# First version of a raw-Bass fused pre-norm graph-attention kernel: five hand-synchronised engine programs over 8 batches, with hi/lo float32r scores, a four-row softmax ring and a double-buffered residual path

A Trainium2 kernel in raw Bass, reviewed for correctness before it was run.

## The reference

~~~python
import numpy as np
import jax
import jax.numpy as jnp
def _softmax(x, axis=-1):
    return jax.nn.softmax(x, axis=axis)
def _gelu(x):
    return jax.nn.gelu(x, approximate=True)
def _silu(x):
    return jax.nn.silu(x)
def _sigmoid(x):
    return jax.nn.sigmoid(x)
def _layernorm(x, axis=-1, eps=1e-05):
    m = jnp.mean(x, axis=axis, keepdims=True)
    v = jnp.var(x, axis=axis, keepdims=True)
    return (x - m) / jnp.sqrt(v + eps)
def _scatter_add(tgt, idx, src, axis=0):
    return tgt.at[idx].add(src)
def _segment_sum(src, seg, n):
    return jax.ops.segment_sum(src, seg, n)
kernel_name = 'mk_adj_preln_d1_adj_r2_e0acf6'
def setup_inputs(seed: int=0):
    np.random.seed(seed)
    _w = jnp.asarray
    def _rec_inputs():
        import jax
        import jax.numpy as jnp
        _gk = jax.random.key(seed)
        x = -0.0002928 + 1 * jax.random.normal(jax.random.fold_in(_gk, 1), (8, 1024, 256), jnp.float32)
        _w = (1.0 + jnp.arange(1024, dtype=jnp.float32)) ** (-0.5)
        _w = _w / _w.mean()
        _pij = jnp.clip(0.0078125 * _w[:, None] * _w[None, :], 0.0, 1.0)
        _a = jax.random.uniform(jax.random.fold_in(_gk, 2), (1024, 1024)) < _pij
        _af = _a.astype(jnp.float32)
        adj = _af
        return (x, adj)
    x, adj = _rec_inputs()
    def _L0_gnn_setup():
        import jax, jax.numpy as jnp
        import numpy as np
        B, N, D, H = (4, 1024, 256, 8)
        HD = D // H
        key = jax.random.key(seed)
        ks = jax.random.split(key, 10)
        x = jax.random.normal(ks[0], (B, N, D), dtype=jnp.float32)
        adj = (jax.random.uniform(ks[1], (N, N)) < 0.1).astype(jnp.float32)
        s = 1.0 / np.sqrt(D)
        Wq = jax.random.normal(ks[2], (D, D), dtype=jnp.float32) * s
        Wk = jax.random.normal(ks[3], (D, D), dtype=jnp.float32) * s
        Wv = jax.random.normal(ks[4], (D, D), dtype=jnp.float32) * s
        Wo = jax.random.normal(ks[5], (D, D), dtype=jnp.float32) * s
        bq = jnp.zeros((D,), jnp.float32)
        bk = jnp.zeros((D,), jnp.float32)
        bv = jnp.zeros((D,), jnp.float32)
        bo = jnp.zeros((D,), jnp.float32)
        return {'x': x, 'adj': adj, 'Wq': Wq, 'bq': bq, 'Wk': Wk, 'bk': bk, 'Wv': Wv, 'bv': bv, 'Wo': Wo, 'bo': bo}
    _L0_gnn_all = _L0_gnn_setup()
    _L0_gnn_in = {k: v for k, v in _L0_gnn_all.items() if k in ('Wq', 'bq', 'Wk', 'bk', 'Wv', 'bv', 'Wo', 'bo')}
    del _L0_gnn_all
    return {'x': x, 'adj': adj, 'L0_gnn_Wq': _L0_gnn_in['Wq'], 'L0_gnn_bq': _L0_gnn_in['bq'], 'L0_gnn_Wk': _L0_gnn_in['Wk'], 'L0_gnn_bk': _L0_gnn_in['bk'], 'L0_gnn_Wv': _L0_gnn_in['Wv'], 'L0_gnn_bv': _L0_gnn_in['bv'], 'L0_gnn_Wo': _L0_gnn_in['Wo'], 'L0_gnn_bo': _L0_gnn_in['bo']}
def reference(x, adj, L0_gnn_Wq, L0_gnn_bq, L0_gnn_Wk, L0_gnn_bk, L0_gnn_Wv, L0_gnn_bv, L0_gnn_Wo, L0_gnn_bo):
    import jax
    import jax.numpy as jnp
    def _L0_gnn_ref(x, adj, Wq, bq, Wk, bk, Wv, bv, Wo, bo):
        import jax, jax.numpy as jnp
        import numpy as np
        B, N, D, H = (4, 1024, 256, 8)
        HD = D // H
        b, n, d = x.shape
        q = (x @ Wq + bq).reshape(b, n, H, HD)
        k = (x @ Wk + bk).reshape(b, n, H, HD)
        v = (x @ Wv + bv).reshape(b, n, H, HD)
        scores = jnp.einsum('bqhd,bkhd->bhqk', q, k) / jnp.sqrt(jnp.float32(HD))
        scores = scores + (1.0 - adj)[None, None, :, :] * -1000000000.0
        attn = jax.nn.softmax(scores, axis=-1)
        out = jnp.einsum('bhqk,bkhd->bqhd', attn, v).reshape(b, n, d)
        return out @ Wo + bo
    h = jnp.maximum(_layernorm(x, axis=-1), 0.0)
    x = x + _L0_gnn_ref(h, adj, L0_gnn_Wq, L0_gnn_bq, L0_gnn_Wk, L0_gnn_bk, L0_gnn_Wv, L0_gnn_bv, L0_gnn_Wo, L0_gnn_bo)
    return x
_drawn_inputs = setup_inputs
def setup_inputs(seed=0):
    import zlib
    import numpy as np
    out = dict(_drawn_inputs(seed))
    spreads = {'L0_gnn_bq': (0.0, 0.701),
     'L0_gnn_bk': (0.0, 0.8),
     'L0_gnn_bv': (0.0, 0.1),
     'L0_gnn_bo': (0.0, 0.1)}
    factors = {}
    for name, (base, spread) in spreads.items():
        noise = np.random.default_rng([zlib.crc32(name.encode()), seed]).standard_normal(out[name].shape)
        drawn = base * np.exp(spread * noise) if base else spread * noise
        out[name] = jnp.asarray(drawn.astype(out[name].dtype))
    for name, factor in factors.items():
        out[name] = (out[name] * factor).astype(out[name].dtype)
    return out
~~~

## The kernel

A first version; none has passed the check yet.

The kernel computes layernorm, ReLU, masked 8-head attention, the output projection and the residual for 8 batches of 1024 tokens. Each engine runs its own `Fori` over batches, ordered only by monotone semaphores. Queries and keys are split into float32r high and low parts and stacked by DMA on the contraction axis, so one 128-deep matmul gives nearly fp32 scores. Preparation of the next phase or batch, the normaliser transposes and the output projection share one PSUM bank, `ps_side`, in fixed slots between the attention rows.

~~~python
from contextlib import ExitStack
import concourse.bass as bass
from concourse import mybir
F32 = mybir.dt.float32
F32R = mybir.dt.float32r
ALU = mybir.AluOpType
ACT = mybir.ActivationFunctionType
P = 128
BANK = 512
BATCH, TOKENS, DIM, HEADS = 8, 1024, 256, 8
HEAD_DIM = DIM // HEADS
PARTS = P // HEAD_DIM
PHASES = HEADS // PARTS
TILES = TOKENS // P
DCH = DIM // P
CHUNKS = TOKENS // BANK
UNIT_TILES = 2
UNIT_Q = UNIT_TILES * P
UNIT_ROWS = UNIT_TILES * PARTS
UNITS = TILES // UNIT_TILES
ROWS = UNITS * UNIT_ROWS
BATCH_ROWS = PHASES * ROWS
BATCH_UNITS = PHASES * UNITS
RING = 4
EPS = 1e-5
MASKED = 1e9
START_MIN = 3.0e38
QK_STEPS = 2 * CHUNKS
V_STEPS = TILES * P // BANK
HT_STEPS = DCH * CHUNKS
PREP_STEPS = HT_STEPS + QK_STEPS + V_STEPS
BATCH_STEPS = HT_STEPS + 2 * (QK_STEPS + V_STEPS) + BATCH_UNITS + UNITS
STACK_DMAS = 2 * PARTS * PARTS
QK_SLOTS = {0: (0, 0), 1: (0, 1), 2: (1, 0), 3: (1, 1), 4: (2, 0), 5: (2, 1), 8: (3, 0), 9: (3, 1)}
V_SLOTS = ({10: (0, 0), 11: (0, 1), 12: (1, 0), 13: (1, 1)},
           {12: (0, 0), 13: (0, 1), 16: (1, 0), 17: (1, 1)})
HT_SLOTS = {24: 0, 25: 1, 26: 2, 27: 3}
O_SLOTS = {10: (0, 0), 11: (0, 1), 18: (1, 0), 19: (1, 1), 26: (2, 0), 27: (2, 1)}
NORM_ROW = 1
STATS_SLOT = 10
def gnn_kernel(nc, x, adj, Wq, bq, Wk, bk, Wv, bv, Wo, bo, out):
    SCALE = float(HEAD_DIM) ** -0.5
    x_v = x.rearrange("b (t p) d -> b p t d", p=P)
    out_v = out.rearrange("b (t p) d -> b p t d", p=P)
    adj_v = adj.rearrange("(t p) k -> p t k", p=P)
    with ExitStack() as ctx:
        def sb(name, shape, dt=F32):
            return ctx.enter_context(nc.sbuf_tensor(name, shape, dt))
        def pb(name, shape, dt=F32):
            return ctx.enter_context(nc.psum_tensor(name, shape, dt))
        def sem(name):
            return ctx.enter_context(nc.semaphore(name))
        mask = sb("mask", [P, TILES, TOKENS])
        q_stack = [sb(f"q_stack{g}", [P, PARTS, TOKENS], F32R) for g in range(PHASES)]
        k_stack = [sb(f"k_stack{g}", [P, PARTS, TOKENS], F32R) for g in range(PHASES)]
        rows = sb("rows", [P, RING, TOKENS])
        turned_p = sb("turned_p", [P, PARTS, TILES, UNIT_Q])
        hi = [sb(f"{n}_hi", [P, TOKENS], F32R) for n in "qk"]
        lo = [sb(f"{n}_lo", [P, TOKENS], F32R) for n in "qk"]
        ht = sb("ht", [P, DCH, TOKENS])
        xn = sb("xn", [P, TILES, DIM])
        v = [sb(f"v{g}", [P, TILES, P]) for g in range(PHASES)]
        w = {n: sb(f"w{n}", [P, DCH, DIM]) for n in "qkvo"}
        heads_t = [sb("heads_t0", [P, TOKENS]), sb("heads_t1", [P, 2, UNIT_Q])]
        res = sb("res", [P, 2, UNIT_TILES, DIM])
        inv_wide = sb("inv_wide", [P, UNIT_TILES, PARTS, HEAD_DIM])
        inv_t = sb("inv_t", [P, UNIT_Q])
        ident = sb("ident", [P, P])
        bv_row = sb("bv_row", [P, DIM])
        bo_row = sb("bo_row", [P, DIM])
        bias = {n: sb(f"b{n}_col", [P, PHASES]) for n in "qk"}
        row_min = sb("row_min", [P, RING])
        row_sum = sb("row_sum", [P, 2, UNIT_ROWS])
        row_inv = sb("row_inv", [P, UNIT_ROWS])
        stats = sb("stats", [P, TILES, 6])
        mean_var = sb("mean_var", [P, TILES, 2])
        ln = {n: sb(f"ln_{n}", [P, TILES]) for n in ("neg_mean", "var", "power", "rstd", "t0", "t1", "t2")}
        ps_scores = [pb(f"ps_scores{i}", [P, TOKENS]) for i in range(2)]
        ps_turn = [pb(f"ps_turn{i}", [P, PARTS, P]) for i in range(2)]
        ps_heads = pb("ps_heads", [P, BANK])
        ps_side = pb("ps_side", [P, BANK])
        weights_in = sem("weights_in")
        mask_in = sem("mask_in")
        x_in = sem("x_in")
        res_in = sem("res_in")
        stacked = [sem(f"stacked{g}") for g in range(PHASES)]
        out_stored = sem("out_stored")
        weights_ready = sem("weights_ready")
        mask_ready = sem("mask_ready")
        ident_ready = sem("ident_ready")
        stats_done = sem("stats_done")
        moments_done = sem("moments_done")
        ln_chain = sem("ln_chain")
        normed = sem("normed")
        scores_done = sem("scores_done")
        masked = sem("masked")
        exp_done = sem("exp_done")
        turn_a = sem("turn_a")
        turn_b = sem("turn_b")
        copied_a = sem("copied_a")
        copied_b = sem("copied_b")
        heads_done = sem("heads_done")
        inv_done = sem("inv_done")
        inv_spread = sem("inv_spread")
        inv_turned = sem("inv_turned")
        inv_copied = sem("inv_copied")
        heads_normed = sem("heads_normed")
        ht_turned = sem("ht_turned")
        ht_done = sem("ht_done")
        qk_done = sem("qk_done")
        hi_done = sem("hi_done")
        lo_done = sem("lo_done")
        v_done = sem("v_done")
        v_ready = sem("v_ready")
        o_done = sem("o_done")
        res_ready = sem("res_ready")
        out_ready = sem("out_ready")
        def row(b, g, i):
            return b * BATCH_ROWS + (g * ROWS + i)
        def unit(b, g, u):
            return b * BATCH_UNITS + (g * UNITS + u)
        def ahead(g, i, k):
            return g * ROWS + i + k
        def qk_step(b, g, s):
            return b * (2 * QK_STEPS) + (g * QK_STEPS + s)
        def v_step(b, g, s):
            return b * (2 * V_STEPS) + (g * V_STEPS + s)
        order = []
        for g in range(PHASES):
            for i in range(ROWS):
                if i in QK_SLOTS and QK_SLOTS[i][1] == 0:
                    order.append(("qk", g, QK_SLOTS[i][0]))
                if i in V_SLOTS[g] and V_SLOTS[g][i][1] == 0:
                    order.append(("v", g, V_SLOTS[g][i][0]))
                if g == 0 and i in HT_SLOTS:
                    order.append(("ht", g, HT_SLOTS[i]))
                if g == 1 and i in O_SLOTS and O_SLOTS[i][1] == 0:
                    order.append(("o", g, O_SLOTS[i][0]))
                if i % UNIT_ROWS == UNIT_ROWS - 1:
                    order.append(("inv", g, i // UNIT_ROWS))
        order.append(("o", 1, UNITS - 1))
        assert len(order) == BATCH_STEPS
        def batches(eng, body):
            with eng.Fori(0, BATCH - 1) as b:
                body(b, False)
            body(BATCH - 1, True)
        block = ctx.enter_context(nc.Block())
        @block.sync
        def _(sp):
            def load_x(b):
                sp.dma_start(xn[:], x_v[b]).then_inc(x_in, 16)
            def stack(bg, g, rows_before):
                sp.wait_ge(scores_done, rows_before)
                for t, dst, parts in ((0, q_stack[g], (hi[0], lo[0], hi[0], lo[0])),
                                      (1, k_stack[g], (hi[1], hi[1], lo[1], lo[1]))):
                    sp.wait_ge(lo_done, qk_step(bg, g, QK_STEPS - 2 + t) + 1)
                    for r in range(PARTS):
                        for h in range(PARTS):
                            sp.dma_start(dst[r * HEAD_DIM:(r + 1) * HEAD_DIM, h, :].bitcast(F32),
                                         parts[r][h * HEAD_DIM:(h + 1) * HEAD_DIM, :].bitcast(F32)
                                         ).then_inc(stacked[g], 16)
            load_x(0)
            for n, src in zip("qkvo", (Wq, Wk, Wv, Wo)):
                sp.dma_start(w[n][:], src.rearrange("(c p) n -> p c n", p=P)).then_inc(weights_in, 16)
            for n, src in zip("qk", (bq, bk)):
                sp.dma_start(bias[n][:], src.rearrange("(g p) -> p g", p=P), allow_slow_non_contiguous=True).then_inc(weights_in, 16)
            for row_t, src in ((bv_row, bv), (bo_row, bo)):
                sp.dma_start(row_t[:], src.partition_broadcast(P)).then_inc(weights_in, 16)
            sp.dma_start(mask[:], adj_v).then_inc(mask_in, 16)
            stack(0, 0, 0)
            def body(b, last):
                if not last:
                    sp.wait_ge(ht_turned, b * HT_STEPS + HT_STEPS)
                    load_x(b + 1)
                stack(b, 1, row(b, 0, 0))
                def load_res(u):
                    if u >= 2:
                        sp.wait_ge(out_stored, (b * UNITS + (u - 1)) * 16)
                    else:
                        sp.wait_ge(out_stored, (b * UNITS) * 16)
                    sp.dma_start(res[:, u % 2], x_v[b, :, u * UNIT_TILES:(u + 1) * UNIT_TILES, :]
                                 ).then_inc(res_in, 16)
                load_res(0)
                load_res(1)
                if not last:
                    stack(b + 1, 0, row(b, 1, 0))
                for u in range(UNITS):
                    sp.wait_ge(out_ready, b * UNITS + (u + 1))
                    sp.dma_start(out_v[b, :, u * UNIT_TILES:(u + 1) * UNIT_TILES, :], res[:, u % 2]
                                 ).then_inc(out_stored, 16)
                    if u + 2 < UNITS:
                        load_res(u + 2)
            batches(sp, body)
            sp.wait_ge(out_stored, BATCH * UNITS * 16)
        @block.gpsimd
        def _(pool):
            pool.memset(ident[:], 0.0).then_inc(turn_b, RING)
            pool.wait_ge(turn_b, RING)
            pool.affine_select(out=ident[:], in_=ident[:], compare_op=ALU.not_equal, fill=1.0, base=0,
                               pattern=[[-1, P]], channel_multiplier=1).then_inc(ident_ready, 1)
            pool.memset(ln["power"][:], -0.5).then_inc(ln_chain, 1)
            pool.wait_ge(weights_in, 8 * 16)
            LN_STEPS = 7
            def own():
                pool.wait_ge(ident_ready, 1)
            def norm(b):
                base = b * LN_STEPS + 1
                own()
                pool.wait_ge(moments_done, b * TILES + TILES)
                mean, var = mean_var[:, :, 0], mean_var[:, :, 1]
                pool.tensor_scalar(ln["neg_mean"][:], mean, -1.0, None, ALU.mult).then_inc(ln_chain, 1)
                pool.tensor_scalar(ln["var"][:], var, EPS, None, ALU.add).then_inc(ln_chain, 1)
                pool.wait_ge(ln_chain, base + 2)
                pool.tensor_tensor(ln["t0"][:], ln["var"][:], ln["power"][:], ALU.pow).then_inc(ln_chain, 1)
                pool.wait_ge(ln_chain, base + 3)
                pool.tensor_tensor(ln["t1"][:], ln["t0"][:], ln["t0"][:], ALU.mult).then_inc(ln_chain, 1)
                pool.wait_ge(ln_chain, base + 4)
                pool.tensor_tensor(ln["t2"][:], ln["t1"][:], ln["var"][:], ALU.mult).then_inc(ln_chain, 1)
                own()
                pool.wait_ge(ln_chain, base + 5)
                pool.tensor_scalar(ln["t1"][:], ln["t2"][:], -0.5, 1.5, ALU.mult, ALU.add).then_inc(ln_chain, 1)
                pool.wait_ge(ln_chain, base + 6)
                pool.tensor_tensor(ln["rstd"][:], ln["t0"][:], ln["t1"][:], ALU.mult).then_inc(ln_chain, 1)
                own()
                pool.wait_ge(ln_chain, base + 7)
                for t in range(TILES):
                    pool.tensor_scalar(xn[:, t, :], xn[:, t, :], ln["neg_mean"][:, t:t + 1],
                                       ln["rstd"][:, t:t + 1], ALU.add, ALU.mult).then_inc(normed, 1)
            norm(0)
            def body(b, last):
                for g in range(PHASES):
                    for u in range(UNITS):
                        own()
                        pool.wait_ge(inv_done, unit(b, g, u) + 1)
                        pool.wait_ge(inv_turned, unit(b, g, u))
                        pool.tensor_copy(inv_wide[:], row_inv[:].rearrange("p (t h) -> p t h", h=PARTS)
                                         .unsqueeze(3).to_broadcast([P, UNIT_TILES, PARTS, HEAD_DIM])
                                         ).then_inc(inv_spread, 1)
                        if g == 0 and u == 1 and not last:
                            norm(b + 1)
                        if g == 0 and u == 3 or g == 1 and u < UNITS - 1:
                            k = 0 if g == 0 else u + 1
                            pool.wait_ge(res_in, (b * UNITS + (k + 1)) * 16)
                            pool.tensor_tensor(res[:, k % 2], res[:, k % 2],
                                               bo_row[:].unsqueeze(1).to_broadcast([P, UNIT_TILES, DIM]),
                                               ALU.add).then_inc(res_ready, 1)
            batches(pool, body)
        @block.scalar
        def _(act):
            def exp(m, n):
                act.wait_ge(masked, n + 1)
                u, j = m // UNIT_ROWS, m % UNIT_ROWS
                nc.scalar.activation(rows[:, m % RING, :], rows[:, m % RING, :], ACT.Exp,
                                     bias=row_min[:, m % RING:m % RING + 1], scale=-1.0,
                                     accum_out=row_sum[:, u % 2, j:j + 1]).then_inc(exp_done, 1)
            def copy_a(b, g, i):
                act.wait_ge(turn_a, row(b, g, i) + 1)
                t, h = i // PARTS % UNIT_TILES, i % PARTS
                nc.scalar.activation(turned_p[:, h, 0:PARTS, t * P:(t + 1) * P], ps_turn[0][:], ACT.Copy
                                     ).then_inc(copied_a, 1)
            def high_part(b, g, s):
                act.wait_ge(qk_done, qk_step(b, g, s) + 1)
                nc.scalar.activation(hi[s % 2][:, s // 2 * BANK:(s // 2 + 1) * BANK], ps_side[:], ACT.Identity,
                                     bias=bias["qk"[s % 2]][:, g:g + 1]).then_inc(hi_done, 1)
            def copy_ht(b, s):
                act.wait_ge(ht_turned, b * HT_STEPS + (s + 1))
                c, k = s // DCH, s % DCH
                nc.scalar.activation(ht[:, k, c * BANK:(c + 1) * BANK], ps_side[:], ACT.Relu).then_inc(ht_done, 1)
            def copy_inv(b, g, u):
                act.wait_ge(inv_turned, unit(b, g, u) + 1)
                act.wait_ge(heads_normed, unit(b, g, u))
                nc.scalar.activation(inv_t[:], ps_side[:, 0:UNIT_Q], ACT.Copy).then_inc(inv_copied, 1)
            act.wait_ge(weights_ready, 2)
            for s in range(HT_STEPS):
                copy_ht(0, s)
            for s in range(QK_STEPS):
                high_part(0, 0, s)
            exp(0, 0)
            def body(b, last):
                for g in range(PHASES):
                    for i in range(ROWS):
                        m = ahead(g, i, 1)
                        if not (last and m >= BATCH_ROWS):
                            exp(m, row(b, 0, m))
                        if i >= 1 and QK_SLOTS.get(i - 1, (0, 0))[1] == 1 and not (last and g == 1):
                            s = QK_SLOTS[i - 1][0]
                            if s == 0:
                                act.wait_ge(stacked[g], (b + 1) * (STACK_DMAS * 16))
                            high_part(*((b, 1) if g == 0 else (b + 1, 0)), s)
                        if g == 0 and i - 1 in HT_SLOTS and not last:
                            copy_ht(b + 1, HT_SLOTS[i - 1])
                        copy_a(b, g, i)
                        if i % UNIT_ROWS == UNIT_ROWS - 1:
                            copy_inv(b, g, i // UNIT_ROWS)
            batches(act, body)
        @block.vector
        def _(dve):
            def mask_row(m, n, qt):
                dve.wait_ge(mask_ready, 1)
                dve.wait_ge(scores_done, n + 1)
                dve.wait_ge(turn_b, n + 1)
                nc.vector.tensor_tensor_reduce(out=rows[:, m % RING, :], in0=ps_scores[m % 2][:],
                                               in1=mask[:, qt, :], scale=1.0, scalar=START_MIN,
                                               op0=ALU.add, op1=ALU.min,
                                               accum_out=row_min[:, m % RING:m % RING + 1]).then_inc(masked, 1)
            def tile_of(m):
                return m % ROWS // PARTS
            def copy_b(b, g, i):
                dve.wait_ge(turn_b, row(b, g, i) + (RING + 1))
                t, h = i // PARTS % UNIT_TILES, i % PARTS
                nc.vector.tensor_copy(turned_p[:, h, PARTS:TILES, t * P:(t + 1) * P], ps_turn[1][:]
                                      ).then_inc(copied_b, 1)
            def low_part(b, g, s):
                dve.wait_ge(hi_done, qk_step(b, g, s) + 1)
                cols = slice(s // 2 * BANK, (s // 2 + 1) * BANK)
                nc.vector.scalar_tensor_tensor(out=lo[s % 2][:, cols], in0=ps_side[:],
                                               scalar=bias["qk"[s % 2]][:, g:g + 1],
                                               in1=hi[s % 2][:, cols].bitcast(F32),
                                               op0=ALU.add, op1=ALU.subtract).then_inc(lo_done, 1)
            def copy_v(b, g, s):
                dve.wait_ge(v_done, v_step(b, g, s) + 1)
                nc.vector.tensor_tensor(v[g][:, s * PARTS:(s + 1) * PARTS, :],
                                        ps_side[:].rearrange("p (t n) -> p t n", n=P),
                                        bv_row[:, g * P:(g + 1) * P].unsqueeze(1).to_broadcast([P, PARTS, P]),
                                        ALU.add).then_inc(v_ready, 1)
            def moments(b, t):
                if t == 0:
                    dve.wait_ge(x_in, (b + 1) * 16)
                nc.vector.bn_stats(stats[:, t, :], xn[:, t, :]).then_inc(stats_done, 1)
                dve.wait_ge(x_in, 16)
                dve.wait_ge(stats_done, b * TILES + (t + 1))
                nc.vector.bn_aggr(mean_var[:, t, :], stats[:, t, :]).then_inc(moments_done, 1)
            def invert(b, g, u):
                dve.wait_ge(exp_done, (unit(b, g, u) + 1) * UNIT_ROWS)
                dve.wait_ge(inv_spread, unit(b, g, u))
                nc.vector.reciprocal(row_inv[:], row_sum[:, u % 2, :]).then_inc(inv_done, 1)
            def norm_heads(b, g, u):
                dve.wait_ge(inv_copied, unit(b, g, u) + 1)
                dve.wait_ge(heads_done, unit(b, g, u) + 1)
                dst = heads_t[0][:, u * UNIT_Q:(u + 1) * UNIT_Q] if g == 0 else heads_t[1][:, u % 2, :]
                nc.vector.tensor_tensor(dst, ps_heads[:, 0:UNIT_Q], inv_t[:], ALU.mult
                                        ).then_inc(heads_normed, 1)
            def finish(b, u):
                dve.wait_ge(o_done, b * UNITS + (u + 1))
                dve.wait_ge(res_ready, b * UNITS + (u + 1))
                nc.vector.tensor_tensor(res[:, u % 2], ps_side[:].rearrange("p (t d) -> p t d", d=DIM),
                                        res[:, u % 2], ALU.add).then_inc(out_ready, 1)
            for t in range(TILES):
                moments(0, t)
            dve.wait_ge(weights_in, 8 * 16)
            nc.vector.tensor_scalar(w["q"][:], w["q"][:], -SCALE, None, ALU.mult).then_inc(weights_ready, 1)
            nc.vector.tensor_scalar(bias["q"][:], bias["q"][:], -SCALE, None, ALU.mult).then_inc(weights_ready, 1)
            dve.wait_ge(weights_ready, 2)
            for s in range(QK_STEPS):
                low_part(0, 0, s)
            dve.wait_ge(mask_in, 16)
            nc.vector.tensor_scalar(mask[:], mask[:], 1.0, -MASKED, ALU.subtract, ALU.mult).then_inc(mask_ready, 1)
            dve.wait_ge(mask_ready, 1)
            for s in range(V_STEPS):
                copy_v(0, 0, s)
            mask_row(0, 0, 0)
            mask_row(1, 1, 0)
            def body(b, last):
                for g in range(PHASES):
                    for i in range(ROWS):
                        m = ahead(g, i, 2)
                        if not (last and m >= BATCH_ROWS):
                            mask_row(m, row(b, 0, m), tile_of(m))
                        if i >= 1 and QK_SLOTS.get(i - 1, (0, 0))[1] == 1 and not (last and g == 1):
                            low_part(*((b, 1) if g == 0 else (b + 1, 0)), QK_SLOTS[i - 1][0])
                        if V_SLOTS[g].get(i - 1, (0, 0))[1] == 1 and not (last and g == 1):
                            copy_v(*((b, 1) if g == 0 else (b + 1, 0)), V_SLOTS[g][i - 1][0])
                        if g == 1 and O_SLOTS.get(i - 1, (0, 0))[1] == 1:
                            finish(b, O_SLOTS[i - 1][0])
                        if g == 0 and STATS_SLOT <= i < STATS_SLOT + TILES and not last:
                            moments(b + 1, i - STATS_SLOT)
                        copy_b(b, g, i)
                        if i % UNIT_ROWS == UNIT_ROWS - 2:
                            invert(b, g, i // UNIT_ROWS)
                        if i % UNIT_ROWS == NORM_ROW:
                            if i > UNIT_ROWS:
                                norm_heads(b, g, i // UNIT_ROWS - 1)
                            elif g == 1:
                                norm_heads(b, 0, UNITS - 1)
                norm_heads(b, 1, UNITS - 1)
                finish(b, UNITS - 1)
            batches(dve, body)
        @block.tensor
        def _(pe):
            def side_wait(b, what, g, s, last):
                names = [o for o in order if not (last and (o[0] == "ht" or (o[1] == 1 and o[0] in ("qk", "v"))))]
                k = names.index((what, g, s))
                if k == 0:
                    pe.wait_ge(out_ready, b * UNITS)
                    pe.wait_ge(v_ready, v_step(b, 0, V_STEPS - 1) + 1)
                    return
                kind, pg, ps = names[k - 1]
                nb, ng = (b, 1) if pg == 0 else (b + 1, 0)
                if kind == "qk":
                    pe.wait_ge(lo_done, qk_step(nb, ng, ps) + 1)
                elif kind == "v":
                    pe.wait_ge(v_ready, v_step(nb, ng, ps) + 1)
                elif kind == "ht":
                    pe.wait_ge(ht_done, (b + 1) * HT_STEPS + (ps + 1))
                elif kind == "inv":
                    pe.wait_ge(inv_copied, unit(b, pg, ps) + 1)
                else:
                    pe.wait_ge(out_ready, b * UNITS + (ps + 1))
            def scores(m, n, wait_free=True):
                g, i = m // ROWS % PHASES, m % ROWS
                qt, h = i // PARTS, i % PARTS
                if wait_free:
                    pe.wait_ge(masked, n - 1)
                for c in range(CHUNKS):
                    mm = nc.tensor.matmul(ps_scores[m % 2][:, c * BANK:(c + 1) * BANK],
                                          q_stack[g][:, h, qt * P:(qt + 1) * P],
                                          k_stack[g][:, h, c * BANK:(c + 1) * BANK], start=True, stop=True)
                mm.then_inc(scores_done, 1)
            def turn(b, g, i):
                n = row(b, g, i)
                pe.wait_ge(exp_done, n + 1)
                for half, (bank, done, copied) in enumerate(((ps_turn[0], turn_a, copied_a),
                                                            (ps_turn[1], turn_b, copied_b))):
                    pe.wait_ge(copied, n)
                    for k in range(PARTS):
                        kt = half * PARTS + k
                        tr = nc.tensor.transpose(bank[:, k, :], rows[:, i % RING, kt * P:(kt + 1) * P], ident[:])
                    tr.then_inc(done, 1)
            def qk(b, g, s, k):
                n = "qk"[s % 2]
                mm = nc.tensor.matmul(ps_side[:], w[n][:, k, g * P:(g + 1) * P],
                                      ht[:, k, s // 2 * BANK:(s // 2 + 1) * BANK],
                                      start=(k == 0), stop=(k == DCH - 1))
                if k == DCH - 1:
                    mm.then_inc(qk_done, 1)
            def values(g, s, half):
                for t in range(half * 2, half * 2 + 2):
                    tok = slice((s * PARTS + t) * P, (s * PARTS + t + 1) * P)
                    for k in range(DCH):
                        mm = nc.tensor.matmul(ps_side[:, t * P:(t + 1) * P], ht[:, k, tok],
                                              w["v"][:, k, g * P:(g + 1) * P], start=(k == 0), stop=(k == DCH - 1))
                if half == 1:
                    mm.then_inc(v_done, 1)
            def turn_ht(s):
                c, k = s // DCH, s % DCH
                for t in range(PARTS):
                    tr = nc.tensor.transpose(ps_side[:, t * P:(t + 1) * P],
                                             xn[:, c * PARTS + t, k * P:(k + 1) * P], ident[:])
                tr.then_inc(ht_turned, 1)
            def project_out(u, half):
                t = half
                q0 = u * UNIT_Q + t * P
                lhs = (heads_t[0][:, q0:q0 + P], heads_t[1][:, u % 2, t * P:(t + 1) * P])
                for g in range(PHASES):
                    mm = nc.tensor.matmul(ps_side[:, t * DIM:(t + 1) * DIM], lhs[g], w["o"][:, g, :],
                                          start=(g == 0), stop=(g == PHASES - 1))
                if half == 1:
                    mm.then_inc(o_done, 1)
            def turn_inv():
                for t in range(UNIT_TILES):
                    tr = nc.tensor.transpose(ps_side[:, t * P:(t + 1) * P],
                                             inv_wide[:, t].rearrange("p h d -> p (h d)"), ident[:])
                tr.then_inc(inv_turned, 1)
            def heads(g):
                for kt in range(TILES):
                    for h in range(PARTS):
                        mm = nc.tensor.matmul(ps_heads[h * HEAD_DIM:(h + 1) * HEAD_DIM, 0:UNIT_Q],
                                              v[g][:, kt, h * HEAD_DIM:(h + 1) * HEAD_DIM],
                                              turned_p[:, h, kt, :], start=(kt == 0), stop=(kt == TILES - 1))
                mm.then_inc(heads_done, 1)
            pe.wait_ge(ident_ready, 1)
            pe.wait_ge(normed, TILES)
            for s in range(HT_STEPS):
                if s:
                    pe.wait_ge(ht_done, s)
                turn_ht(s)
            pe.wait_ge(weights_ready, 2)
            pe.wait_ge(ht_done, HT_STEPS)
            for s in range(QK_STEPS):
                if s:
                    pe.wait_ge(lo_done, s)
                for k in range(DCH):
                    qk(0, 0, s, k)
            pe.wait_ge(lo_done, QK_STEPS)
            for s in range(V_STEPS):
                if s:
                    pe.wait_ge(v_ready, s)
                values(0, s, 0)
                values(0, s, 1)
            pe.wait_ge(stacked[0], STACK_DMAS * 16)
            scores(0, 0, False)
            scores(1, 1, False)
            scores(2, 2)
            def body(b, last):
                for g in range(PHASES):
                    for i in range(ROWS):
                        turn(b, g, i)
                        m = ahead(g, i, 3)
                        if not (last and m >= BATCH_ROWS):
                            if m % ROWS == 0:
                                pe.wait_ge(stacked[1 - g], (b + (1 + g)) * (STACK_DMAS * 16))
                            scores(m, row(b, 0, m))
                        prepare = not (last and g == 1)
                        ng = 1 - g
                        if i in QK_SLOTS and prepare:
                            s, k = QK_SLOTS[i]
                            if k == 0:
                                side_wait(b, "qk", g, s, last)
                            qk(b, ng, s, k)
                        if i in V_SLOTS[g] and prepare:
                            s, half = V_SLOTS[g][i]
                            if half == 0:
                                side_wait(b, "v", g, s, last)
                            values(ng, s, half)
                        if g == 0 and i in HT_SLOTS and not last:
                            s = HT_SLOTS[i]
                            side_wait(b, "ht", g, s, last)
                            if s == 0:
                                pe.wait_ge(normed, (b + 2) * TILES)
                            turn_ht(s)
                        if g == 1 and i in O_SLOTS:
                            u, half = O_SLOTS[i]
                            if half == 0:
                                side_wait(b, "o", g, u, last)
                                pe.wait_ge(heads_normed, unit(b, 1, u) + 1)
                            project_out(u, half)
                        if i % UNIT_ROWS == UNIT_ROWS - 1:
                            u = i // UNIT_ROWS
                            side_wait(b, "inv", g, u, last)
                            pe.wait_ge(inv_spread, unit(b, g, u) + 1)
                            turn_inv()
                            pe.wait_ge(copied_a, row(b, g, i) + 1)
                            pe.wait_ge(copied_b, row(b, g, i) + 1)
                            pe.wait_ge(heads_normed, unit(b, g, u))
                            heads(g)
                side_wait(b, "o", 1, UNITS - 1, last)
                pe.wait_ge(heads_normed, unit(b, 1, UNITS - 1) + 1)
                project_out(UNITS - 1, 0)
                project_out(UNITS - 1, 1)
            batches(pe, body)
_INS = ["x", "adj", "L0_gnn_Wq", "L0_gnn_bq", "L0_gnn_Wk", "L0_gnn_bk", "L0_gnn_Wv", "L0_gnn_bv",
        "L0_gnn_Wo", "L0_gnn_bo"]
def kernel(**inputs):
    import numpy as _np
    import concourse.bacc as _bacc
    from concourse.bass_utils import run_bass_kernel_spmd as _run
    nc = _bacc.Bacc("TRN2", target_bir_lowering=False, num_devices=1)
    arrays, args = {}, []
    for name in _INS:
        a = _np.ascontiguousarray(inputs[name])
        arrays[f"in_{name}"] = a
        args.append(nc.dram_tensor(f"in_{name}", a.shape, mybir.dt.from_np(a.dtype), kind="ExternalInput").ap())
    args.append(nc.dram_tensor("out_0", (BATCH, TOKENS, DIM), F32, kind="ExternalOutput").ap())
    gnn_kernel(nc, *args)
    r = _run(nc, [arrays], core_ids=[0])
    return r.results[0]["out_0"]
~~~

## The check

The check is the build for the chip, then a run in the instruction-level simulator with its race detector on. The run must end, and the outputs must be finite and agree with the reference within bounds. The ways it can end:

A. it passes
B. a data race: two accesses to the same memory (SBUF, PSUM or DRAM) that nothing orders, a PSUM bank conflict among them
C. a semaphore race: a wait that different increments can meet, or an increment or clear that is not ordered with a wait and can change what the wait sees
D. deadlock or hang: instructions wait on each other for ever, whether the build finds the cycle, the simulator stops, or the run times out
E. NaN or inf turns up in an output or on the way
F. wrong values: finite, but they differ from the reference by more than the check allows
G. a read of memory that was never written or still holds another tile's data, or an access out of bounds
H. the build refuses the kernel: no space, an operand or instruction that the hardware rules do not allow, or a check of the builder such as low-precision accumulation
I. the chip stops the program with an error

## The review, before the run

**Space.** The large SBUF tensors sum to 211,456 bytes per partition and the small ones add under 1 KiB. That is tight but below about 208 KiB. PSUM uses 4 + 2 + 1 + 1 = 8 banks.

**Score ring: safe.**
- `scores` waits `masked >= n - 1`, so the bank of row n-2 has been drained.
- `mask_row` waits `turn_b >= n + 1`. With the initial `then_inc(turn_b, RING)`, this means row n-4 has been transposed.
- The Pool increment of `turn_b` precedes every PE increment through `ident_ready`.
- `row_min` follows the same ring. `row_sum[u % 2]` is protected by DVE order, since `invert(u-2)` precedes the mask of unit u.

**`turned_p`, `ps_turn`, `ps_heads`: safe.** The next unit's copies wait for a transpose that PE issues after `heads(g)`. `heads` waits for both copy counters and `heads_normed`. The four heads write different quadrants, so their `start` flags do not clear each other.

**`ps_side`: safe.** `order` has 14 + 14 = 28 entries, equal to `BATCH_STEPS`. Every entry waits for its predecessor's last reader. `low_part` waits `hi_done`, so ACT and DVE do not read the bank together. No half-finished group straddles an `inv` slot (i = 7, 15, 23, 31). The list filtered for the last batch is consistent.

**Stacks: safe.** 32 DMAs share `stacked[g]`, but every waiter asks for the full `(b+1)*512` or `(b+2)*512`. The next stack on that semaphore starts only afterwards. `hi` and `lo` are rewritten only after that total. `weights_in` (8*16) and `mask_in` are also waited at totals, as is `x_in` at each batch's first tile.

**Layernorm: safe.** `ln_chain` advances 7 per batch from 1. `xn` reloads after `ht_turned` reaches `(b+1)*4`.

**Deadlock.** Walking slot i across engines, PE needs exp(i), mask(i+1) and copies of i-1, all issued at slot i-1. The unit-end chain invert → spread → turn_inv → copy_inv closes. No cycle was found.

**Numerics: sound.** Negated scores plus (1-adj)·1e9, the row minimum and `exp(min - s)` give a stable softmax. Fully masked rows come out uniform, as in the reference.

**Least trusted: `res_in`.** SP issues `load_res(0)` and `load_res(1)` back to back. Both only wait `out_stored >= b*UNITS*16`, and both do `.then_inc(res_in, 16)`. Pool then waits `pool.wait_ge(res_in, (b * UNITS + (k + 1)) * 16)`.

For b = 0 and k = 0 that is 16, while 32 increments can be in flight. The Trainium skill's page "DMA: Bandwidth & Descriptors" says completion is not FIFO per issuing engine. It adds that a wait for 16·(k+1) can pass on a mixture of two DMAs' increments. So 16 can come from the second load, or from eight engines of each, while `res[:, 0]` has not fully landed and Pool is already adding `bo_row` to it.

The later waits are no firmer:
- k = 1 waits for 32. `load_res(2)` needs `out_ready` 1, and that chain includes only `res_ready` 1 and `inv_spread` of unit (1,0). Pool signals that spread before its k = 1 wait.
- Nothing therefore orders the third load after the k = 1 wait. The same holds for k = 2 and `load_res(3)`.
- Only k = 3 waits for everything that can have been issued.

`out_stored` does not have this fault, because each of its waits equals the number of stores issued so far. In practice the loads land long before Pool looks, so the values would probably be right. A detector that works from ordering would still object. One semaphore per `res` slot would close the gap.

**Lesser doubts.** These are builder acceptance of the float32r operands filled through bitcast DMAs, `pow` on Pool, and the memset increment of 4. A detector that treats one queue's DMAs as ordered would let `res_in` through.

Chances: A 0.29, B 0.08, C 0.46, D 0.03, E 0.01, F 0.04, G 0.01, H 0.07, I 0.01.

Forecast: C

## The result

The version failed with a semaphore race.

~~~text
SemaphoreRace: Pool (I-415) waits for semaphore $103 res_in >= 16, which can be met by SP (I-164) (incremented it to 16) and also by SP (I-170) (incremented it to 32): on hardware the wait may pass after either.
~~~

## The repair

A later version passed the same check. Against the failing version:

~~~diff
--- before.py
+++ after.py
@@ -82,7 +82,7 @@
         weights_in = sem("weights_in")
         mask_in = sem("mask_in")
         x_in = sem("x_in")
-        res_in = sem("res_in")
+        res_in = [sem(f"res_in{i}") for i in range(2)]
         stacked = [sem(f"stacked{g}") for g in range(PHASES)]
         out_stored = sem("out_stored")
         weights_ready = sem("weights_ready")
@@ -140,6 +140,8 @@
                     order.append(("inv", g, i // UNIT_ROWS))
         order.append(("o", 1, UNITS - 1))
         assert len(order) == BATCH_STEPS
+        def held(eng, count):
+            return count if isinstance(count, int) else eng.snap(eng.to_reg(count))
         def batches(eng, body):
             with eng.Fori(0, BATCH - 1) as b:
                 body(b, False)
@@ -179,7 +181,7 @@
                     else:
                         sp.wait_ge(out_stored, (b * UNITS) * 16)
                     sp.dma_start(res[:, u % 2], x_v[b, :, u * UNIT_TILES:(u + 1) * UNIT_TILES, :]
-                                 ).then_inc(res_in, 16)
+                                 ).then_inc(res_in[u % 2], 16)
                 load_res(0)
                 load_res(1)
                 if not last:
@@ -205,8 +207,9 @@
                 pool.wait_ge(ident_ready, 1)
             def norm(b):
                 base = b * LN_STEPS + 1
+                count = held(pool, b * TILES + TILES)
                 own()
-                pool.wait_ge(moments_done, b * TILES + TILES)
+                pool.wait_ge(moments_done, count)
                 mean, var = mean_var[:, :, 0], mean_var[:, :, 1]
                 pool.tensor_scalar(ln["neg_mean"][:], mean, -1.0, None, ALU.mult).then_inc(ln_chain, 1)
                 pool.tensor_scalar(ln["var"][:], var, EPS, None, ALU.add).then_inc(ln_chain, 1)
@@ -216,13 +219,15 @@
                 pool.tensor_tensor(ln["t1"][:], ln["t0"][:], ln["t0"][:], ALU.mult).then_inc(ln_chain, 1)
                 pool.wait_ge(ln_chain, base + 4)
                 pool.tensor_tensor(ln["t2"][:], ln["t1"][:], ln["var"][:], ALU.mult).then_inc(ln_chain, 1)
+                count = held(pool, base + 5)
                 own()
-                pool.wait_ge(ln_chain, base + 5)
+                pool.wait_ge(ln_chain, count)
                 pool.tensor_scalar(ln["t1"][:], ln["t2"][:], -0.5, 1.5, ALU.mult, ALU.add).then_inc(ln_chain, 1)
                 pool.wait_ge(ln_chain, base + 6)
                 pool.tensor_tensor(ln["rstd"][:], ln["t0"][:], ln["t1"][:], ALU.mult).then_inc(ln_chain, 1)
+                count = held(pool, base + 7)
                 own()
-                pool.wait_ge(ln_chain, base + 7)
+                pool.wait_ge(ln_chain, count)
                 for t in range(TILES):
                     pool.tensor_scalar(xn[:, t, :], xn[:, t, :], ln["neg_mean"][:, t:t + 1],
                                        ln["rstd"][:, t:t + 1], ALU.add, ALU.mult).then_inc(normed, 1)
@@ -230,9 +235,10 @@
             def body(b, last):
                 for g in range(PHASES):
                     for u in range(UNITS):
+                        made, before = held(pool, unit(b, g, u) + 1), held(pool, unit(b, g, u))
                         own()
-                        pool.wait_ge(inv_done, unit(b, g, u) + 1)
-                        pool.wait_ge(inv_turned, unit(b, g, u))
+                        pool.wait_ge(inv_done, made)
+                        pool.wait_ge(inv_turned, before)
                         pool.tensor_copy(inv_wide[:], row_inv[:].rearrange("p (t h) -> p t h", h=PARTS)
                                          .unsqueeze(3).to_broadcast([P, UNIT_TILES, PARTS, HEAD_DIM])
                                          ).then_inc(inv_spread, 1)
@@ -240,7 +246,7 @@
                             norm(b + 1)
                         if g == 0 and u == 3 or g == 1 and u < UNITS - 1:
                             k = 0 if g == 0 else u + 1
-                            pool.wait_ge(res_in, (b * UNITS + (k + 1)) * 16)
+                            pool.wait_ge(res_in[k % 2], (b * (UNITS // 2) + (k // 2 + 1)) * 16)
                             pool.tensor_tensor(res[:, k % 2], res[:, k % 2],
                                                bo_row[:].unsqueeze(1).to_broadcast([P, UNIT_TILES, DIM]),
                                                ALU.add).then_inc(res_ready, 1)
@@ -296,9 +302,10 @@
         @block.vector
         def _(dve):
             def mask_row(m, n, qt):
+                count = held(dve, n + 1)
                 dve.wait_ge(mask_ready, 1)
-                dve.wait_ge(scores_done, n + 1)
-                dve.wait_ge(turn_b, n + 1)
+                dve.wait_ge(scores_done, count)
+                dve.wait_ge(turn_b, count)
                 nc.vector.tensor_tensor_reduce(out=rows[:, m % RING, :], in0=ps_scores[m % 2][:],
                                                in1=mask[:, qt, :], scale=1.0, scalar=START_MIN,
                                                op0=ALU.add, op1=ALU.min,
@@ -327,8 +334,9 @@
                 if t == 0:
                     dve.wait_ge(x_in, (b + 1) * 16)
                 nc.vector.bn_stats(stats[:, t, :], xn[:, t, :]).then_inc(stats_done, 1)
+                count = held(dve, b * TILES + (t + 1))
                 dve.wait_ge(x_in, 16)
-                dve.wait_ge(stats_done, b * TILES + (t + 1))
+                dve.wait_ge(stats_done, count)
                 nc.vector.bn_aggr(mean_var[:, t, :], stats[:, t, :]).then_inc(moments_done, 1)
             def invert(b, g, u):
                 dve.wait_ge(exp_done, (unit(b, g, u) + 1) * UNIT_ROWS)
~~~

## Which parts matter

Each of these was run through the same check:

- the repair without its part at lines 208 to 220 (from `own()`) of the failing version: passed the check
- the repair without its part at lines 224 to 225 (from `own()`) of the failing version: passed the check
- the repair without its part at lines 299 to 331 (from `dve.wait_ge(mask_ready, 1)`) of the failing version: passed the check

## Why

**The fault.** All four residual loads of a batch signal one semaphore:

`sp.dma_start(res[:, u % 2], x_v[b, :, u * UNIT_TILES:(u + 1) * UNIT_TILES, :]).then_inc(res_in, 16)`

SP runs `load_res(0)` and then `load_res(1)`. For `u < 2` both wait only `out_stored >= (b * UNITS) * 16`, which is 0 in the first trip. Nothing on Pool's side lies between them, so both can be in flight together.

Pool waits `pool.wait_ge(res_in, (b * UNITS + (k + 1)) * 16)`. The value 16 occurs only at b = 0, k = 0. By then up to 32 increments may have been issued, 16 from each load. Sixteen can therefore be the first load, the second load, or a mixture.

The tool reports this. The wait for 16 "can be met by SP (I-164) (incremented it to 16) and also by SP (I-170) (incremented it to 32)". Each load adds 16 and these are the first two increments of `res_in`, so by count they are the two loads of the first trip. Pool then adds `bo_row` into `res[:, 0]` with no proof that this slot has landed.

The same reasoning reaches k = 1 and k = 2:
- `load_res(2)` waits for store 0, which needs `out_ready` 1, hence `res_ready` 1 and `inv_spread` of unit (1,0). It needs nothing later from Pool, and Pool gives both before its k = 1 wait.
- `load_res(3)` stands the same way to the k = 2 wait.

The message names only the first wait; the other two are read from the code.

**The cure.** By reading, three edits do it:
- `res_in = [sem(f"res_in{i}") for i in range(2)]`
- `.then_inc(res_in[u % 2], 16)`
- `pool.wait_ge(res_in[k % 2], (b * (UNITS // 2) + (k // 2 + 1)) * 16)`

Each slot takes two loads per batch. The waits are 2b+1 for k = 0 and k = 1, and 2b+2 for k = 2 and k = 3, times 16.

A slot's next load is ordered behind the wait for the previous one, as it already was in the failing version. `load_res(2)` waits for store 0. Store 0 needs `out_ready`, which needs `res_ready` 1, which Pool gives after its k = 0 wait. `load_res(3)` follows k = 1 in the same way. The next batch's loads wait for all four stores, and so follow k = 2 and k = 3.

At each wait, every load issued so far on that semaphore must have finished. This is a real ordering and not a silenced check.

**The rest of the diff.** `held` computes a loop-dependent count into a register before a run of waits; it changes no count and no semaphore. Leaving out the `held` lines at 208 to 220, at 224 to 225, or at 299 to 331 still passed, so none of these three is needed by itself.

**Not settled.** The `made, before = held(...)` line in Pool's body was not left out in any run. By reading, it has no bearing on `res_in`. Dropping all the `held` lines together, so that only the three `res_in` edits remain, is not run.

## On a chip

It can do harm: the Trainium skill's page "DMA: Bandwidth & Descriptors" reports stale data measured on trn2 when two DMAs in flight shared a semaphore and a wait passed on the later one's increments. Here Pool could add `bo_row` to bytes of `res` that have not arrived, and a late landing could overwrite the sum. The first two loads of a batch are issued well before Pool's k = 0 wait, so it may seldom show there; no chip run is shown.

## The review in hindsight

The review was right, and named the semaphore, the two loads and the first wait. The deciding step was to compare what a wait asks for with what may already have been issued: "For b = 0 and k = 0 that is 16, while 32 increments can be in flight." It then asked of each later wait whether the next load could be issued before it.

The same test cleared the neighbours. `stacked`, `weights_in` and `out_stored` are each waited at the full total issued so far, and the tool's message names none of them. The fix it proposed, "One semaphore per `res` slot would close the gap", is the one in the repair.

It kept 0.29 for a pass, partly on the thought that a detector might treat one queue's DMAs as ordered. The message shows that this detector does not take the two loads as ordered, which agrees with the cited page's statement that completion is not FIFO per issuing engine.

## What to carry to other kernels

For every wait on a DMA semaphore, add up the increments of all DMAs that may have been issued by then. If the sum exceeds the awaited value, and the extra DMAs can be issued before the awaited ones have landed, the wait does not say which transfer landed, even when one engine issues them all in order. For a double-buffered load, give each slot its own semaphore, and check that a slot's next load is ordered behind the wait for its previous one. Where many DMAs share a semaphore, check that every waiter asks for the total of all that can have been issued before the awaited ones have landed, as the waits on `stacked` do here.
